# A change to a kernel

A Trainium2 kernel in raw Bass. Each change is traced through the code before it is run; then its result is given, and at the end why.

## The inputs

From the reference program:

~~~python
kernel_name = 'mk_gnn_preln_d4_gnn_r32_a3ace4'
~~~

The reference program's inputs, by name, type and shape:

~~~text
x: float32 [3125, 256]
src: int32 [53125]
dst: int32 [53125]
edge_attr_64: float32 [53125, 64]
edge_type_64: int32 [53125]
L0_gnn_eW1: float32 [576, 512]
L0_gnn_eb1: float32 [512]
L0_gnn_eW2: float32 [512, 256]
L0_gnn_eb2: float32 [256]
L0_gnn_nW1: float32 [512, 512]
L0_gnn_nb1: float32 [512]
L0_gnn_nW2: float32 [512, 256]
L0_gnn_nb2: float32 [256]
L0_gnn_ln_gamma: float32 [256]
L0_gnn_ln_beta: float32 [256]
L1_gnn_query_emb: float32 [256]
L1_gnn_Wq: float32 [256, 256]
L1_gnn_bq: float32 [256]
L1_gnn_Wk: float32 [256, 256]
L1_gnn_bk: float32 [256]
L1_gnn_Wv: float32 [256, 256]
L1_gnn_bv: float32 [256]
L1_gnn_rel_w: float32 [64, 64]
L1_gnn_Wo: float32 [256, 256]
L1_gnn_bo: float32 [256]
L1_gnn_gamma: float32 [256]
L1_gnn_beta: float32 [256]
L2_gnn_Wq: float32 [256, 256]
L2_gnn_bq: float32 [256]
L2_gnn_Wk: float32 [256, 256]
L2_gnn_bk: float32 [256]
L2_gnn_Wv: float32 [256, 256]
L2_gnn_bv: float32 [256]
L2_gnn_We: float32 [64, 256]
L2_gnn_be: float32 [256]
L2_gnn_bias: float32 [256]
L3_gnn_W: float32 [256, 256]
L3_gnn_att_src: float32 [256]
L3_gnn_att_dst: float32 [256]
L3_gnn_bias: float32 [256]
L3_gnn_W_ih: float32 [1024, 256]
L3_gnn_W_hh: float32 [1024, 256]
~~~

## The kernel

This version passes the check below. Parts that the changes do not touch are left out, as marked.

~~~python
import concourse.bass as bass
from concourse import mybir
from contextlib import ExitStack
import numpy as np
F32 = mybir.dt.float32
BF16 = mybir.dt.bfloat16
I32 = mybir.dt.int32
I16 = mybir.dt.int16
ALU = mybir.AluOpType
ACT = mybir.ActivationFunctionType
AX = mybir.AxisListType
P = 128
N_NODES = 3125
N_EDGES = 53125
D = 256
D2 = 2 * D
ED = 64
NB = -(-N_NODES // P)
NL = NB * P
QE = 4
EDGE_P = P
EDGE_C = -(-N_EDGES // EDGE_P)
N_PAD = EDGE_C * EDGE_P
SPAN = 104
COLS = 16
HERE = 4
# ... lines 27 to 30 left out
RING_0 = 4
# ... lines 32 to 39 stand in the diff
BIG = 3.0e38
# ... lines 41 to 47 left out
EROW = ED + 2
WIDE_N, WIDE_K = 4, 4
KEPT_TURNS = 14
KEPT = KEPT_TURNS * P
XROW = D + 4
STEP_ROWS = P * QE
NEAR_STEPS = 128
DUMP_ROW = (NEAR_STEPS + AQ) * STEP_ROWS
SORTED_ROWS = 2 * NEAR_STEPS * STEP_ROWS
BLANK_ROWS = DUMP_ROW // P // 8
# ... lines 58 to 61 left out
    def sb(self, name, shape, dt=F32):
        return self.ctx.enter_context(self.nc.sbuf_tensor(f"{self.name}_{name}", shape, dt))
    def ps(self, name, shape, dt=F32):
        return self.ctx.enter_context(self.nc.psum_tensor(f"{self.name}_{name}", shape, dt))
    def sem(self, name):
        s = self.nc.alloc_semaphore(f"{self.name}_{name}")
        self.sems.append(s)
        return s
# ... lines 70 to 73 left out
    def __init__(self, eng, sem, base=0):
        self.eng, self.sem, self.base, self.n = eng, sem, base, 0
# ... lines 76 to 79 left out
    def put(self, ins):
        self.n += 1
        ins.then_inc(self.sem, 1)
        return self.n
    def until(self, n):
        self.eng.wait_ge(self.sem, self.base + n)
def bc(ap, axis, shape):
    return ap.unsqueeze(axis).broadcast_to(shape)
# ... lines 88 to 92 left out
        ph = Phase(nc, ctx, "first")
        rows = ph.sb("rows", [SPAN, 2, EDGE_C // SPAN, EDGE_P], I32)
# ... lines 95 to 127 left out
                step(dve.tensor_copy(S["src_i"][:, :], ps[0][0:EDGE_P, 0:EDGE_C]))
# ... lines 129 to 139 left out
        last = pe.matmul(ps, S["to_lane"][:, :, h], spread[:, part, h, :, :].rearrange("p b v -> p (b v)"),
                         start=(part == 0 and h == 0), stop=(part == 1 and h == NB - 1))
# ... lines 142 to 144 left out
        self.i, self.S = i, S
        sb = lambda name, shape, dt=F32: ctx.enter_context(nc.sbuf_tensor(f"steps{i}_{name}", shape, dt))
# ... lines 147 to 151 left out
        self.place = sb("place", [P, P])
        self.begun = sb("begun", [NB, P])
# ... lines 154 to 160 left out
        S = self.S
# ... lines 162 to 169 left out
        S, i = self.S, self.i
# ... lines 171 to 177 left out
        step(dve.tensor_scalar(self.values[:, 2, :], S["ones"][0:NB, :], S["iota_p"][0:NB, 0:1], None, ALU.mult))
# ... lines 179 to 185 left out
        S, i, w = self.S, self.i, self.w
# ... lines 187 to 195 left out
        many, less, far = S["many"], self.less, self.far
# ... lines 197 to 217 left out
        ph = Phase(nc, ctx, "order")
# ... lines 219 to 226 left out
        many = flat[:, 6 * D * 13:6 * D * 13 + NL // 2].bitcast(I16)
# ... lines 228 to 301 left out
                step(dve.tensor_scalar(part[:, 1, :, 0], S["ones"][:, 0:NB], S["iota_p"][:, 0:1], None, ALU.mult))
# ... lines 303 to 381 left out
def rank_edges(nc, S, A, steps0, steps1):
# ... lines 383 to 386 left out
    with ExitStack() as ctx:
        ph = Phase(nc, ctx, "rank")
# ... lines 389 to 392 left out
        TILE = P * COLS // 2
        tile = lambda a, dt, rows: S["H"].rearrange("p b f -> p (b f)")[0:rows, a * TILE:(a + 2) * TILE].bitcast(dt).rearrange("p (h n c) -> p h n c", h=2, c=COLS)
# ... lines 395 to 399 left out
        above = ph.sb("above", [EDGE_P, EDGE_C])
        part_i = above[:, :].bitcast(I32)
        zeros = ph.sb("zeros", [P, EDGE_C + 1], BF16)
        place = ph.sb("place", [EDGE_P, EDGE_C])
        dump = ph.sb("dump", [EDGE_P, 1])
        deg = ph.sb("deg", [P, NB])
# ... lines 406 to 412 stand in the diff
        i0 = ph.sb("i0", [P, NB], I32)
        i1 = ph.sb("i1", [P, NB], I32)
        node_w = ph.sb("node_w", [P, NB, 2])
        node_i = ph.sb("node_i", [P, NB, 2], I32)
# ... lines 417 to 420 left out
        big2 = S["big2"].rearrange("p b f -> p (b f)")
        before = big[:, 0:NB * EVEN].bitcast(BF16).rearrange("p (h n t) -> p h n t", h=2, n=NB)
# ... lines 423 to 456 left out
        GROUPS = P // WIDE_K
# ... lines 458 to 463 stand in the diff
        s_row = [s_row0, s_row1]
        cols = lambda t: slice(t * COLS, (t + 1) * COLS)
        CH, CH1 = 19, 11
        with nc.Block() as block:
            @block.sync
            def _(sp):
# ... lines 470 to 475 left out
                with sp.Fori(0, n) as t:
                    hold(sp, s_got[0], wide_uses(t, 0) * (16 * WIDE_K))
                    at = sp.value_load(store_at[0:1, 0:1], min_val=0, max_val=KEPT)
                    for g in range(GROUPS):
                        k = g % WIDE_N
                        hold(sp, s_got[k], wide_uses(t, g) * (16 * WIDE_K))
# ... lines 482 to 487 stand in the diff
                    sp.wait_ge(s_rec1, t + 1)
# ... lines 489 to 494 left out
            def _(pool):
# ... lines 496 to 521 left out
                    hold(pool, s_kept[k], wide_uses(n, 0) * 16)
# ... lines 523 to 529 stand in the diff
                    steps0.find_pe(pe, psF, s_found)
# ... lines 531 to 605 left out
            def _(dve):
# ... lines 607 to 632 left out
# ... lines 633 to 638 stand in the diff
# ... lines 639 to 641 left out
                step(dve.tensor_scalar(part_i, S["src_i"][:, :], 7, None, ALU.logical_shift_right))
# ... lines 643 to 706 left out
                def look_up(t):
# ... lines 708 to 711 left out
                    step(dve.tensor_tensor(look, psL[t % 2][0:EDGE_P, 0:COLS * NB].rearrange("p (c n) -> p c n", n=NB),
# ... lines 713 to 721 stand in the diff
# ... lines 722 to 732 left out
# ... lines 733 to 750 stand in the diff
# ... lines 751 to 753 left out
                    turn(dve.tensor_tensor(quad[:, :], steps1.place[:, :], psF[:, 0:P], ALU.add))
# ... lines 755 to 766 left out
class RowScatter:
    def __init__(self, ph, S, A, first, groups, ring=ROW_RING):
        self.S, self.first, self.groups, self.ring = S, first, groups, ring
        self.row = ph.sb("row_out", [EDGE_P, ring, HERE, SROW])
        self.idx = ph.sb("row_idx", [EDGE_P, ring, HERE], I32)
        self.loaded = [ph.sem(f"row_loaded{k}") for k in range(ring)]
        self.stored = [ph.sem(f"row_stored_{k}") for k in range(ring)]
        self.cleared = ph.sem("rows_cleared")
        self.features = A["edge_all"][:, 0:ED].rearrange("(t p) f -> p t f", p=EDGE_P)
    def clear(self, dve):
        dve.memset(self.row[:, :, :, :], 0.0).then_inc(self.cleared, 1)
    def load_group(self, sp, k, g):
        at = bass.ds((g + self.first) * HERE, HERE)
        sp.dma_start(self.row[:, k, :, 0:ED], self.features[:, at, :]).then_inc(self.loaded[k], 16)
# ... lines 781 to 791 stand in the diff
            out=self.S["sorted_d"][:, :], out_offset=bass.IndirectOffsetOnAxis(ap=self.idx[:, k, j:j + 1], axis=0),
            in_=self.row[:, k, j, :], in_offset=None).then_inc(self.stored[k], 16)
    def some(self, pool, begin, count):
        for i in range(begin, begin + count):
            g, j = i // HERE, i % HERE
            if j == 0:
                pool.wait_ge(self.loaded[g % self.ring], (g // self.ring + 1) * 48)
            self.one(pool, g % self.ring, j)
    def finish(self, pool):
        for k in range(self.ring):
            pool.wait_ge(self.stored[k], len(range(k, self.groups, self.ring)) * HERE * 16)
def shared(nc, ctx):
    S = {}
    def sb(name, shape, dt=F32):
        S[name] = ctx.enter_context(nc.sbuf_tensor(name, shape, dt))
    def dram(name, shape, dt=F32):
        S[name] = nc.dram_tensor(name, shape, dt).ap()
# ... lines 809 to 817 left out
    sb("ones", [P, P])
# ... lines 819 to 831 left out
    sb("place_i", [EDGE_P, EDGE_C], I32)
# ... lines 833 to 845 left out
    def sb(name, shape, dt=F32):
        S[name] = ctx.enter_context(nc.sbuf_tensor(name, shape, dt))
    sb("src_i", [EDGE_P, EDGE_C], I32)
# ... lines 849 to 853 left out
    sb("many", [P, 1])
    S["to_lane"] = S["state"][:, NB * D - P * NB // 2:NB * D].bitcast(BF16).rearrange("p (n h) -> p n h", h=NB)
def uses(t, q, ring):
    return t * (AQ // ring) + (q // ring + 1)
def hold(eng, sem, value):
    eng.wait_ge(sem, value)
    eng.nop(nofuse=True)
# ... lines 861 to 863 left out
    def load(self, ap):
        self.eng.reg_load(self.reg, ap)
    def clear(self):
        self.eng.reg_mov(self.reg, 0)
    def value(self):
        return self.eng.snap(self.reg, min_val=0, max_val=NB - 1)
def rows_of(ap, n):
    return ap.rearrange("(a n) -> a n", a=1).broadcast_to([P, n])
def all_heads(ap, heads):
    return ap.rearrange("p b (h d) -> p b h d", h=heads)
def make_tables(nc, S, A, layer):
    gat = layer == 3
    L = "L3_gnn_" if gat else "L0_gnn_"
    NA = D + 2 if gat else D2
    NO = 0 if gat else D2
    ROW = XROW if gat else D2
    ROWS_OUT = 3
    tab = S[f"tab{layer}"]
    with ExitStack() as ctx:
        ph = Phase(nc, ctx, f"make{layer}")
# ... lines 884 to 899 left out
        psA = [ph.ps(f"psA{i}", [P, 512]) for i in range(2)]
        psB = [ph.ps(f"psB{i}", [P, 512]) for i in range(2)]
        psW = ph.ps("psW", [P, 512])
        s_w, s_v, s_var, s_root, s_wr, s_norm, s_h, s_T, s_hT, s_A, s_B, s_row, s_own, s_dummy, s_wT, s_lr = (
            ph.sem(n) for n in ("weights_loaded", "dve_step", "var_ready", "root_ready", "weights_ready",
                                "norm_ready", "h_ready", "h_turned", "hT_ready", "row_sums", "own_sums",
# ... lines 906 to 912 stand in the diff
            @block.sync
            def _(sp):
                def load(to, of):
                    sp.dma_start(to, of, allow_slow_non_contiguous=True).then_inc(s_w, 16)
# ... lines 917 to 1002 left out
            def _(dve):
# ... lines 1004 to 1029 left out
                for b in range(NB):
# ... lines 1031 to 1043 left out
                    if NO:
                        dve.wait_ge(s_B, b + 1)
                        dve.tensor_tensor(S["big2"][:, b, :], psB[b % 2][:, 0:NO], b_own[:, 0:NO], ALU.add).then_inc(s_own, 1)
        ph.close()
def edge_mlp(nc, S, A):
    with ExitStack() as ctx:
# ... lines 1050 to 1056 stand in the diff
        w_edge = ph.sb("w_edge", [P, D2])
# ... lines 1058 to 1060 left out
        s_rec, s_done, s_feat = ([ph.sem(f"{n}{k}") for k in range(RING_0)] for n in ("rec_loaded", "quad_done", "feat_loaded"))
        s_g = [[ph.sem(f"rows{k}_{h}") for h in range(2)] for k in range(RING_0)]
        s_dense = ph.sem("feat_dense")
        s_far = [ph.sem(f"far_feat_loaded{k}") for k in range(RING_0)]
        s_w, s_degrees, s_v, s_T, s_fT, s_x, s_xr, s_open, s_own = (ph.sem(n) for n in (
# ... lines 1066 to 1068 left out
        far = lambda eng: eng.value_load(S["far_turns"][0:1, 0:1], min_val=1, max_val=(NG_PAD - KEPT) // AQ)
# ... lines 1070 to 1074 left out
        with nc.Block() as block:
            @block.sync
            def _(sp):
                def load(t, q):
                    k = q % RING_0
                    sp.wait_ge(s_done[k], uses(t, q, RING_0))
                    sp.dma_start(rec[:, k, :], S["rec_d0"][:, bass.ds(t * AQ + q, 1), :].rearrange("p a f -> p (a f)")).then_inc(s_rec[k], 16)
# ... lines 1082 to 1189 left out
            def _(dve):
# ... lines 1191 to 1193 left out
                scattered.clear(dve)
                n = turns(dve)
                head = Carried(dve, "edge0_dve_head")
                dve.wait_ge(s_rec[0], 16)
# ... lines 1198 to 1204 stand in the diff
                            hold(dve, s_g[k][h], uses(t, q, RING_0) * 32)
                            both = ring[:, k, 2 * h:2 * h + 2, :]
# ... lines 1207 to 1223 stand in the diff
    a = {n: np.ascontiguousarray(v) for n, v in inputs.items()}
    longer = lambda v, of: np.concatenate([v, np.full((N_PAD - N_EDGES,) + v.shape[1:], of, v.dtype)])
    a["src"], a["dst"] = longer(a["src"], NO_NODE), longer(a["dst"], NO_NODE)
    ends = np.stack([a["src"], longer(a.pop("edge_type_64"), 0)], axis=1)
    a["edge_all"] = np.concatenate([longer(a.pop("edge_attr_64"), 0), ends.view(np.float32)], axis=1)
    return a
class NextTables:
    LAG = 3
    def __init__(self, ph, S, A, layer, Y, gamma, beta):
        self.S, self.A, self.layer, self.Y, self.gamma, self.beta = S, A, layer, Y, gamma, beta
        self.heads = (None, 4, 8)[layer]
        self.L = (None, "L1_gnn_", "L2_gnn_")[layer]
        self.tab = S[f"tab{layer}"]
        sb = lambda n, shape: ph.sb(f"next_{n}", shape)
# ... lines 1238 to 1249 left out
        self.ROWS_OUT = 3
        self.row = sb("row", [P, self.ROWS_OUT, D2])
        self.last_row = S["big2"][0:1, 2:6, D + P:D2]
        self.psT, self.psA, self.psB = (ph.ps(f"next_{n}", [P, 512]) for n in ("psT", "psA", "psB"))
# ... lines 1254 to 1259 left out
    def load(self, sp):
        A, L = self.A, self.L
        chunks = lambda ap: ap.rearrange("(c p) n -> p c n", p=P)
        extra = ((self.qe[:, :], A[L + "query_emb"].rearrange("(c p) -> p c", p=P)) if self.layer == 1
                 else (self.b_edge[:, :], rows_of(A[L + "be"], D)))
        for to, of in ((self.w_row[:, :, 0:D], chunks(A[L + "Wk"])), (self.w_row[:, :, D:D2], chunks(A[L + "Wv"])),
                       (self.w_own[:, :, :], chunks(A[L + "Wq"])), (self.b_row[:, 0:D], rows_of(A[L + "bk"], D)),
                       (self.b_row[:, D:D2], rows_of(A[L + "bv"], D)), (self.b_own[:, :], rows_of(A[L + "bq"], D)), extra):
            sp.dma_start(to, of, allow_slow_non_contiguous=True).then_inc(self.s_w, 16)
# ... lines 1269 to 1291 left out
        S = self.S
# ... lines 1293 to 1302 left out
        X, Y = self.S["X"][:, b, :], self.Y[:, b, :]
# ... lines 1304 to 1317 left out
        S, k = self.S, b % self.ROWS_OUT
# ... lines 1319 to 1343 left out
        to = self.hT[:, b % 2, :, :]
# ... lines 1345 to 1355 left out
    def products(self, pe, b):
# ... lines 1357 to 1361 left out
        if b:
            pe.wait_ge(self.s_own, b)
        pe.matmul(self.psB[:, 0:D], self.hT[:, b % 2, 0, :], self.w_own[:, 0, :], start=True, stop=False)
        pe.matmul(self.psB[:, 0:D], self.hT[:, b % 2, 1, :], self.w_own[:, 1, :], start=False, stop=True).then_inc(self.s_B, 1)
def update_nodes(nc, S, A):
    L = "L0_gnn_"
# ... lines 1368 to 1374 stand in the diff
        aggT = ph.sb("aggT", [P, 2, P])
        upT = ph.sb("upT", [P, 4, P])
# ... lines 1377 to 1390 stand in the diff
        ROUNDS = range(NB + N.LAG)
        with nc.Block() as block:
            @block.sync
            def _(sp):
                chunks = lambda ap: ap.rearrange("(c p) n -> p c n", p=P)
# ... lines 1396 to 1411 stand in the diff
                N.clear_dummy(pool)
                for i in ROUNDS:
                    if i < NB:
                        begin = ROWS_N * i // NB
# ... lines 1416 to 1419 left out
                N.stored(pool)
            @block.scalar
            def _(act):
                def turned(b):
# ... lines 1424 to 1432 stand in the diff
                        last = act.activation(upT[:, c, :], psU[:, c, :], ACT.Relu, bias=nb1[:, c:c + 1])
# ... lines 1434 to 1441 stand in the diff
                        act.wait_ge(N.s_wr, 1)
# ... lines 1443 to 1455 left out
            def _(pe):
                def turn(b):
# ... lines 1458 to 1463 left out
                    last.then_inc(s_T, 1)
                def aggregate(b):
                    pe.wait_ge(s_sT, b + 1)
                    if b:
# ... lines 1468 to 1475 stand in the diff
                    pe.wait_ge(s_mT, b + 1)
# ... lines 1477 to 1480 left out
                    last.then_inc(s_U, 1)
                def down(b):
                    pe.wait_ge(s_uT, b + 1)
# ... lines 1484 to 1493 stand in the diff
                    if i >= N.LAG:
                        N.turn(pe, i - N.LAG)
# ... lines 1496 to 1502 stand in the diff
                        pe.wait_ge(N.s_wr, 1)
# ... lines 1504 to 1509 left out
            @block.vector
# ... lines 1511 to 1523 stand in the diff
                        N.scales(dve, step, i - 2)
                    if i >= N.LAG:
                        N.rows(dve, step, i - N.LAG)
# ... lines 1527 to 1529 left out
def attend(nc, S, A, layer):
# ... lines 1531 to 1533 left out
    with ExitStack() as ctx:
        ph = Phase(nc, ctx, f"edge{layer}")
# ... lines 1536 to 1541 left out
        rest = ph.sb("ring", [P, RING - IN_BIG2, QE, D2])
        ring = [S["big2"].rearrange("p b f -> p (b f)")[:, k * QE * D2:(k + 1) * QE * D2].rearrange("p (s f) -> p s f", f=D2)
                for k in range(IN_BIG2)] + [rest[:, k, :, :] for k in range(RING - IN_BIG2)]
# ... lines 1545 to 1556 left out
        so_far = psS[:, 0:D]
        psX = [ph.ps(f"psX{i}", [P, 2, QE // 2, D]) for i in range(2)]
        s_rec, s_feat, s_g = ([ph.sem(f"{n}{k}") for k in range(RING)] for n in ("rec_loaded", "feat_ready", "rows_loaded"))
        s_w, s_v, s_T, s_fT, s_x, s_xr, s_cat, s_exp, s_wr, s_away, s_open, s_terms, s_acc, s_sum = (ph.sem(n) for n in (
            "weights_loaded", "dve_step", "feat_turned", "featT_ready", "keys_ready", "keys_read",
            "scores_ready", "weights_ready", "w_edge_ready", "types_compared",
            "sums_open", "terms_ready", "sum_written", "sum_ready"))
# ... lines 1564 to 1568 left out
        s_far = [ph.sem(f"far_feat_loaded{k}") for k in range(RING)] if layer == 2 else None
        CH = 7 * AQ
        PRE = 5 + (layer == 1)
        with nc.Block() as block:
            @block.sync
            def _(sp):
                def load(t, q, at):
                    k = q % RING
                    if k == RING - 1:
                        sp.wait_ge(s_acc, t * AQ + (q + 2))
                    else:
                        sp.wait_ge(s_terms, t * (2 * AQ) + (2 * q + 1))
                    sp.dma_start(rec[:, k, :], S[f"rec_d{layer - 1}"][:, bass.ds(at, 1), :].rearrange("p a f -> p (a f)")).then_inc(s_rec[k], 16)
# ... lines 1582 to 1590 stand in the diff
# ... lines 1591 to 1594 left out
                else:
                    steps_of = S["sorted_d"].rearrange("(c p r) f -> p c (r f)", p=P, r=QE)
                    m, near, begin = near_turns(sp), near_begin(sp), far_begin(sp)
                    with nc.Fori(0, m, engines=[sp.engine], hint_back_edge=True) as t:
                        for q in range(AQ):
                            load(t, q, t * AQ + q)
                            load_near(q, (t + near) * AQ + q)
# ... lines 1602 to 1608 stand in the diff
            @block.gpsimd
            def _(pool):
# ... lines 1611 to 1613 left out
                def rows(k):
# ... lines 1615 to 1628 left out
                else:
# ... lines 1630 to 1634 left out
                    with nc.Fori(0, far_turns(pool), engines=[pool.engine], hint_back_edge=True) as t:
                        for q in range(AQ):
                            if q == 0:
                                for a in range(TURNED):
# ... lines 1639 to 1645 stand in the diff
                def copy_features(t, k):
                    act.wait_ge(s_T, t * AQ + (k + 1))
                    act.activation(featT[:, k % 4, :, :], psT[k % 2][:, 0:2 * P].rearrange("p (c n) -> p c n", c=2), ACT.Copy).then_inc(s_fT, 1)
                def condense(t, q):
                    hold(act, s_feat[q % RING], uses(t, q, RING) * 16)
                    act.activation(dense[:, q % 4, :, :], feat[:, q % RING, :, 0:ED], ACT.Copy).then_inc(s_dense, 1)
# ... lines 1652 to 1833 left out
def project_out(nc, S, A):
    L, heads = "L1_gnn_", 4
    with ExitStack() as ctx:
        ph = Phase(nc, ctx, "project")
        Y = S["big2"][:, :, 0:D]
        msgT = ph.sb("msgT", [P, 2, 2, P])
        Wo = ph.sb("Wo", [P, 2, D])
        rows = ph.sb("rows", [P, 3, D])
        rl = ph.sb("rl", [P, NB, heads])
# ... lines 1843 to 1849 stand in the diff
        ROUNDS = range(NB + N.LAG)
        with nc.Block() as block:
            @block.sync
            def _(sp):
                sp.dma_start(Wo[:, :, :], A[L + "Wo"].rearrange("(c p) n -> p c n", p=P)).then_inc(s_w, 16)
                for i, (n, sem) in enumerate((("bo", s_w), ("gamma", s_w_norm), ("beta", s_w_norm))):
# ... lines 1856 to 1933 left out
                        dve.tensor_tensor(Y[:, b, :], psY[b % 2][:, 0:D], S["H"][:, b, :], ALU.add).then_inc(s_y, 1)
# ... lines 1935 to 1949 left out
def share_and_make(nc, S, A):
# ... lines 1951 to 1957 stand in the diff
# ... lines 1958 to 1965 left out
        bias = ph.sb("bias", [P, D])
# ... lines 1967 to 1981 left out
        psA = [ph.ps(f"psA{i}", [P, 512]) for i in range(2)]
# ... lines 1983 to 1990 stand in the diff
        ends = lambda b: S["state"][:, (2 * NB + 2 * b + 1) * D:(2 * NB + 2 * b + 1) * D + NA]
        score = lambda i: S["state"][:, (2 * NB + 2) * D:(4 * NB + 2) * D].rearrange("p (b f) -> p b f", f=D2)[:, :, i]
        with nc.Block() as block:
            @block.sync
            def _(sp):
                sp.dma_start(w_nat[:, :, :], A[L + "W"].rearrange("(c p) n -> p c n", p=P)).then_inc(s_w, 16)
                sp.dma_start(bias[:, :], rows_of(A["L2_gnn_bias"], D)).then_inc(s_bias, 16)
                for i, n in enumerate(("att_src", "att_dst")):
                    sp.dma_start(att[:, :, i], A[L + n].rearrange("(c p) -> p c", p=P), allow_slow_non_contiguous=True).then_inc(s_w, 16)
                sp.wait_ge(s_lr, 1)
                sp.dma_start(tab[DUMMY:DUMMY + 1, :], last_row[:, :]).then_inc(s_dummy, 16)
                sp.wait_ge(s_dummy, 16)
            @block.gpsimd
# ... lines 2004 to 2012 stand in the diff
                                            in_=row[:, b % ROWS_OUT, :], in_offset=None).then_inc(s_scat[b % ROWS_OUT], 16)
                for i in range(ROWS_OUT):
                    pool.wait_ge(s_scat[i], 16 * len(range(i, NB, ROWS_OUT)))
            @block.scalar
            def _(act):
# ... lines 2018 to 2027 left out
                for i in range(NB + 2):
# ... lines 2029 to 2031 left out
                    if 1 <= i < NB + 1:
                        b = i - 1
                        act.wait_ge(s_T, b + 1)
                        act.activation(hT[:, b % 2, :, :], psT[b % 2][:, 0:D].rearrange("p (c n) -> p c n", c=2), ACT.Copy).then_inc(s_hT, 1)
                    if i % G == 2 and i // G + 1 < NB // G:
                        find_root(i // G + 1)
                    if i >= 2:
                        b = i - 2
                        act.wait_ge(s_A, b + 1)
# ... lines 2041 to 2047 stand in the diff
# ... lines 2048 to 2050 left out
                pe.wait_ge(s_w, 48)
# ... lines 2052 to 2060 left out
                def turn(b):
                    pe.wait_ge(s_h, b + 1)
                    if b >= 2:
                        pe.wait_ge(s_hT, b - 1)
                    pe.transpose(psT[b % 2][:, 0:P], S["H"][:, b, 0:P], S["ident"][:, :])
                    pe.transpose(psT[b % 2][:, P:D], S["H"][:, b, P:D], S["ident"][:, :]).then_inc(s_T, 1)
# ... lines 2067 to 2073 stand in the diff
                pe.wait_ge(s_wr, 1)
# ... lines 2075 to 2079 left out
            def _(dve):
# ... lines 2081 to 2086 stand in the diff
                dve.nop().then_inc(s_col, 1)
                dve.wait_ge(s_all, 1)
# ... lines 2089 to 2098 stand in the diff
                def share(g):
                    acc = all_heads(S["big"][:, group(g), D:D2], heads)
                    return step.put(dve.tensor_tensor(acc, acc, bc(sc[:, group(g), :], 3, [P, G, heads, D // heads]), ALU.mult))
                def scales(g):
                    dve.wait_ge(s_root, g + 1)
                    step(dve.reciprocal(rstd[:, group(g)], root[:, group(g)]))
                    dve.scalar_tensor_tensor(shift[:, group(g)], mv[:, group(g), 0], -1.0, rstd[:, group(g)], ALU.mult, ALU.mult).then_inc(s_norm, 1)
                shared = share(0)
# ... lines 2107 to 2113 stand in the diff
                    step(last)
                    for b in range(g * G, (g + 1) * G):
                        last = dve.bn_aggr(mv[:, b, :], parts[:, b, :])
# ... lines 2117 to 2126 stand in the diff
        ph.close()
GATES = (0, 3, 2)
def gate_weights(nc, ctx, S):
    S["gate_bias"] = ctx.enter_context(nc.sbuf_tensor("gate_bias", [P, D], F32))
    S["gate_wT"] = ctx.enter_context(nc.sbuf_tensor("gate_wT", [P, 2, 3 * D], F32))
def gat_edges(nc, S, A):
    ROWS = QE + 1
    L = "L3_gnn_"
    with ExitStack() as ctx:
        ph = Phase(nc, ctx, "edge3")
        w_nat = ph.sb("w_nat", [P, 6, D])
        psW = [ph.ps(f"psW{i}", [P, 512]) for i in range(3)]
        s_w, s_wT, s_wc = (ph.sem(n) for n in ("gate_weights_loaded", "gate_weights_turned", "gate_weights_copied"))
        rec = ph.sb("rec", [P, RING, REC], I32)
        ring = S["big2"].rearrange("p b f -> p (b f)")[:, 0:RING * QE * XROW].rearrange("p (k s f) -> p k s f", k=RING, f=XROW)
# ... lines 2142 to 2264 left out
        ph = Phase(nc, ctx, "gate")
        bias, wT = S["gate_bias"], S["gate_wT"]
# ... lines 2267 to 2274 left out
        psT, psA, psB = ([ph.ps(f"{n}{i}", [P, 512]) for i in range(2)] for n in ("psT", "psA", "psB"))
        s_v, s_n, s_st, s_T, s_hT, s_A, s_g, s_c, s_t, s_res = (ph.sem(n) for n in (
            "dve_step", "normalised", "staged", "turned",
            "turned_copied", "gate_sums", "gates_ready", "cell_ready", "cell_tanh", "result_ready"))
# ... lines 2279 to 2359 left out
                    dve.scalar_tensor_tensor(res[:, b % RES, :], cell[:, b % 2, :], 0.5, S["X"][:, b, :], ALU.mult, ALU.add).then_inc(s_res, 1)
# ... lines 2361 to 2373 left out
        S = shared(nc, ctx)
# ... lines 2375 to 2405 left out
~~~

## The check

Each version is built for the chip and then run in the instruction-level simulator with its race detector on. The run must end, and the outputs must be finite and agree with the reference within bounds. A version can fail by a data race, a semaphore race, a deadlock, NaN or inf, wrong values, a read of memory that it has not written, or a refusal by the build. The simulator fills memory that was never written with NaN and refuses most reads of bytes that still belong to an earlier tile.

## Change 1, to the kernel above

~~~diff
--- before.py
+++ after.py
@@ -32,8 +32,9 @@
 AQ = 8
 RING = 8
 ROW_RING = 5
-MAKE_GROUPS, ROW_TURNS, UPDATE_GROUPS = 12, 11, 57
-PROJECT_GROUPS = EDGE_C // HERE - MAKE_GROUPS - UPDATE_GROUPS - ROW_TURNS
+RANK_GROUPS, MAKE_GROUPS, ROW_TURNS, UPDATE_GROUPS = 9, 12, 11, 48
+PROJECT_GROUPS = EDGE_C // HERE - RANK_GROUPS - MAKE_GROUPS - UPDATE_GROUPS - ROW_TURNS
+RANK_COLS = -(-RANK_GROUPS * HERE // COLS) * COLS
 TURNS_MIN = -(-(-(-N_EDGES // (QE * P))) // AQ)
 NG_PAD = -(-(STEPS_MAX + AQ + P) // P) * P
 DUMMY = NL
@@ -406,7 +407,7 @@
         tot = ph.sb("tot", [P, NB])
         cum = ph.sb("cum", [P, NB])
         first = ph.sb("first", [P, NB])
-        begins = ph.sb("begins", [P, NB, NB])
+        begins = S["H"].rearrange("p b f -> p (b f)")[:, 5 * TILE:5 * TILE + NB * NB].rearrange("p (a b) -> p a b", b=NB)
         lane_b = ph.sb("lane_b", [P, NB], BF16)
         no_far = ph.sb("no_far", [P, 1])
         w0 = ph.sb("w0", [P, NB])
@@ -458,6 +459,8 @@
         wide_uses = lambda t, g: t * (GROUPS // WIDE_N) + (g // WIDE_N + 1)
         s_x, s_spread, s_by_lane, s_lanes, s_turned, s_most, s_at = (ph.sem(n) for n in (
             "x_loaded", "nodes_spread", "lanes_summed", "columns_ready", "columns_turned", "most_ready", "begins_ready"))
+        scattered = RowScatter(ph, S, A, 0, RANK_GROUPS, 3)
+        s_placed = ph.sem("first_places_ready")
         s_n1, s_apart, s_begins = (ph.sem(n) for n in ("source_turns_ready", "begins_apart", "begins_spread"))
         s_hot1, s_found1, s_rec1, s_st1, s_made1 = (ph.sem(n) for n in (
             "source_blocks", "source_values", "sources_ready", "sources_stored", "source_step"))
@@ -482,6 +485,8 @@
                         sp.dma_start(S["feat_d"][:, bass.ds(at + g * WIDE_K, WIDE_K), :], wide[:, k, :, :]).then_inc(s_kept[k], 16)
                     sp.wait_ge(s_rec, t + 1)
                     sp.dma_start(S["rec_d0"][:, bass.ds(t * P, P), :], rec[:, :, :]).then_inc(s_st, 16)
+                sp.wait_ge(s_placed, 1)
+                scattered.load(sp)
                 hold(sp, s_n1, 1)
                 m = steps1.turns(sp)
                 with sp.Fori(0, m) as t:
@@ -523,7 +528,9 @@
                 for b in range(NB):
                     pool.indirect_dma_start(out=S["X"][:, b, :], out_offset=None, in_=A["x"][:, :],
                                             in_offset=bass.IndirectOffsetOnAxis(ap=S["x_row"][:, b:b + 1], axis=0)).then_inc(s_x, 16)
+                scattered.some(pool, 0, RANK_GROUPS * HERE)
                 pool.wait_ge(s_x, 16 * NB)
+                scattered.finish(pool)
             @block.tensor
             def _(pe):
                 def find0():
@@ -633,6 +640,7 @@
                 def one_hot_hi(t):
                     return dve.tensor_tensor(oh_hi[:, t % 2, :, :], number[0:EDGE_P, 0:NB, :], bc(shi[:, t, :], 1, [EDGE_P, NB, COLS]), ALU.is_equal)
                 begin0(step)
+                scattered.clear(dve)
                 step(dve.tensor_copy(src_h[:, :, :], folded(S["src_i"][:, :])))
                 step(dve.tensor_scalar(part_i, S["src_i"][:, :], P - 1, None, ALU.bitwise_and))
                 step(dve.tensor_copy(slo[:, :, :], folded(part_i)))
@@ -713,9 +721,23 @@
                                            oh_hi[:, t % 2, :, :].rearrange("p n c -> p c n"), ALU.mult))
                     dve.nop().then_inc(s_lk, 1)
                     step(dve.tensor_reduce(place[:, cols(t)], look, AX.X, ALU.add))
+                def find_places(own):
+                    to, near, far = S["place_i"][:, own], place[:, own].bitcast(I32), S["src_i"][:, own]
+                    step(dve.tensor_tensor(to, place[:, own], above[:, own], ALU.add))
+                    step(dve.tensor_scalar(near, to, P - 1, 2, ALU.bitwise_and, ALU.logical_shift_left))
+                    step(dve.tensor_scalar(far, to, 7, QE - 1, ALU.logical_shift_right, ALU.bitwise_and))
+                    step(dve.tensor_tensor(near, near, far, ALU.bitwise_or))
+                    step(dve.tensor_scalar(far, to, 9, 9, ALU.logical_shift_right, ALU.logical_shift_left))
+                    step(dve.tensor_tensor(near, near, far, ALU.bitwise_or))
+                    step(dve.tensor_scalar(far, to, 7, None, ALU.logical_shift_right))
+                    step(dve.tensor_scalar(near, near, no_far[:, 0:1], None, ALU.mult))
+                    step(dve.tensor_scalar(far, far, many[:, 0:1], None, ALU.mult))
+                    step(dve.tensor_tensor(to, near, far, ALU.add))
                 low(0)
                 for t in range(MAKE_AT):
                     look_up(t)
+                find_places(slice(0, RANK_COLS))
+                dve.nop().then_inc(s_placed, 1)
                 dve.wait_ge(s_iota, 1)
                 n = steps0.turns(dve)
                 with dve.Fori(0, n) as t:
@@ -733,18 +755,8 @@
                     assert turn.n == CH, turn.n
                 for t in range(MAKE_AT, TURNS):
                     look_up(t)
-                to, near, far = S["place_i"][:, :], place[:, :].bitcast(I32), S["src_i"][:, :]
+                find_places(slice(RANK_COLS, EDGE_C))
                 last_col = S["place_i"][:, EDGE_C - 1:EDGE_C]
-                step(dve.tensor_tensor(to, place[:, :], above[:, :], ALU.add))
-                step(dve.tensor_scalar(near, to, P - 1, 2, ALU.bitwise_and, ALU.logical_shift_left))
-                step(dve.tensor_scalar(far, to, 7, QE - 1, ALU.logical_shift_right, ALU.bitwise_and))
-                step(dve.tensor_tensor(near, near, far, ALU.bitwise_or))
-                step(dve.tensor_scalar(far, to, 9, 9, ALU.logical_shift_right, ALU.logical_shift_left))
-                step(dve.tensor_tensor(near, near, far, ALU.bitwise_or))
-                step(dve.tensor_scalar(far, to, 7, None, ALU.logical_shift_right))
-                step(dve.tensor_scalar(near, near, no_far[:, 0:1], None, ALU.mult))
-                step(dve.tensor_scalar(far, far, many[:, 0:1], None, ALU.mult))
-                step(dve.tensor_tensor(to, near, far, ALU.add))
                 step(dve.tensor_tensor(last_col, last_col, dump[:, :], ALU.add))
                 m = steps1.turns(dve)
                 with dve.Fori(0, m) as t:
@@ -781,11 +793,16 @@
         sp.dma_start(self.row[:, k, :, ED].bitcast(I32), self.S["dst_i"][:, at], allow_slow_non_contiguous=True).then_inc(self.loaded[k], 16)
         sp.dma_start(self.idx[:, k, :], self.S["place_i"][:, at]).then_inc(self.loaded[k], 16)
     def load(self, sp):
+        self.load_first(sp)
+        self.load_more(sp)
+    def load_first(self, sp):
         sp.wait_ge(self.cleared, 1)
-        for g in range(self.groups):
+        for g in range(self.ring):
+            self.load_group(sp, g, g)
+    def load_more(self, sp):
+        for g in range(self.ring, self.groups):
             k = g % self.ring
-            if g >= self.ring:
-                sp.wait_ge(self.stored[k], g // self.ring * (16 * HERE))
+            sp.wait_ge(self.stored[k], g // self.ring * (16 * HERE))
             self.load_group(sp, k, g)
     def one(self, pool, k, j):
         pool.indirect_dma_start(
@@ -906,7 +923,7 @@
                                 "row_ready", "own_ready", "dummy_stored", "w_turned", "dummy_ready"))
         s_scat = [ph.sem(f"row_stored{i}") for i in range(ROWS_OUT)]
         n_loads = 3
-        ROWS_AT, ROWS_N = 0, 0 if gat else MAKE_GROUPS
+        ROWS_AT, ROWS_N = RANK_GROUPS, 0 if gat else MAKE_GROUPS
         ROWS_FIRST = 8
         scattered = RowScatter(ph, S, A, ROWS_AT, ROWS_N) if ROWS_N else None
         with nc.Block() as block:
@@ -1050,7 +1067,7 @@
         ph = Phase(nc, ctx, "edge0")
         rec = ph.sb("rec", [P, RING_0, REC], I32)
         feat = ph.sb("feat", [P, RING_0, QE, EROW])
-        scattered = RowScatter(ph, S, A, MAKE_GROUPS, ROW_TURNS, 1)
+        scattered = RowScatter(ph, S, A, RANK_GROUPS + MAKE_GROUPS, ROW_TURNS, 1)
         dense = ph.sb("dense", [P, 2, QE, ED])
         featT = ph.sb("featT", [P, 2, 2, P])
         ring = ph.sb("ring", [P, RING_0, QE, D2])
@@ -1198,7 +1215,7 @@
                 head.load(rec[0:1, 0, R_BLOCK:R_BLOCK + 1])
                 with nc.Fori(0, n, engines=[dve.engine], hint_back_edge=True) as t:
                     step = Chain(dve, s_v, t * CH)
-                    b_next = head.value()
+                    b_next, summed = head.value(), 0
                     for q in range(AQ):
                         k, b = q % RING_0, b_next
                         for h in range(2):
@@ -1207,17 +1224,24 @@
                             dve.wait_ge(s_x, t * (2 * AQ) + (2 * q + h + 1))
                             dve.tensor_tensor(both, psX[:, 2 * h:2 * h + 2, :], both, ALU.add).then_inc(s_xr, 1)
                             if h == 0 and q:
+                                step.until(summed)
                                 dve.nop().then_inc(s_done[(q - 1) % RING_0], 1)
                             if h and q < AQ - 1:
                                 b_next = block_of(dve, t, q + 1)
                             elif h:
                                 hold(dve, s_rec[0], uses(t, AQ, RING_0) * 16)
                                 head.load(rec[0:1, 0, R_BLOCK:R_BLOCK + 1])
+                            if h:
+                                step.until(summed)
+                                dve.nop(nofuse=True)
                             dve.wait_ge(s_xr, t * (2 * AQ) + (2 * q + h + 3))
                             for s in (2 * h, 2 * h + 1):
                                 to = blk(S["big"], b) if s == QE - 1 else psS[:, :]
                                 so_far = psS[:, :] if s else blk(S["big"], b)
-                                step(dve.scalar_tensor_tensor(to, ring[:, k, s, :], 0.0, so_far, ALU.max, ALU.add))
+                                if s % 2:
+                                    step.until(summed)
+                                summed = step.put(dve.scalar_tensor_tensor(to, ring[:, k, s, :], 0.0, so_far, ALU.max, ALU.add))
+                    step.until(summed)
                     dve.nop().then_inc(s_done[k], 1)
         ph.close()
 def laid_out(inputs):
@@ -1368,7 +1392,7 @@
     with ExitStack() as ctx:
         ph = Phase(nc, ctx, "update")
         ROWS_N = UPDATE_GROUPS * HERE
-        scattered = RowScatter(ph, S, A, MAKE_GROUPS + ROW_TURNS, UPDATE_GROUPS, 2)
+        scattered = RowScatter(ph, S, A, RANK_GROUPS + MAKE_GROUPS + ROW_TURNS, UPDATE_GROUPS, 2)
         Y = S["big2"][:, :, 0:D]
         sumsT = ph.sb("sumsT", [P, 4, P])
         hT = ph.sb("hT", [P, 2, 2, P])
@@ -1377,14 +1401,15 @@
         eW2 = ph.sb("eW2", [P, 4, D])
         nW1 = ph.sb("nW1", [P, 4, D2])
         nW2 = ph.sb("nW2", [P, 4, D])
-        eb2 = S["big2"][0:1, 0:2, D + P:D2]
+        eb2 = ph.sb("eb2", [P, 2])
         nb1 = ph.sb("nb1", [P, 4])
         rows = ph.sb("rows", [P, 3, D])
-        deg_row = S["big2"][0:1, :, D:D + P]
+        degrees = S["big2"][:, :, D:D + P]
         psR = ph.ps("psR", [P, 4, P])
         psU = ph.ps("psU", [P, 4, P])
         psH, psM, psY = (ph.ps(n, [P, 512]) for n in ("psH", "psM", "psY"))
         N = NextTables(ph, S, A, 1, Y, rows[:, 1, :], rows[:, 2, :])
+        s_agg = ph.sem("degrees_loaded")
         s_w, s_w_up, s_w_down, s_w_norm, s_v, s_T, s_sT, s_hT, s_M, s_mT, s_U, s_uT, s_Y, s_y = (
             ph.sem(n) for n in ("weights_loaded", "up_loaded", "down_loaded", "norm_loaded", "dve_step", "turned", "sums_copied", "h_copied", "agg_sums",
                                 "agg_copied", "up_sums", "up_ready", "down_sums", "y_ready"))
@@ -1396,16 +1421,17 @@
                 def load(to, of, sem):
                     sp.dma_start(to, of, allow_slow_non_contiguous=True).then_inc(sem, 16)
                 load(eW2[:, :, :], chunks(A[L + "eW2"]), s_w)
-                load(eb2, A[L + "eb2"].rearrange("(a f n) -> a f n", a=1, n=P), s_w)
-                load(deg_row, S["deg_d"].rearrange("(a b n) -> a b n", a=1, n=P), s_w)
+                load(eb2[:, :], A[L + "eb2"].rearrange("(f p) -> p f", p=P), s_agg)
+                load(degrees, rows_of(S["deg_d"], NL).rearrange("p (b n) -> p b n", n=P), s_agg)
+                scattered.load_first(sp)
                 load(nW1[:, :, :], chunks(A[L + "nW1"]), s_w_up)
                 load(nb1[:, :], A[L + "nb1"].rearrange("(c p) -> p c", p=P), s_w_up)
                 load(nW2[:, :, :], chunks(A[L + "nW2"]), s_w_down)
-                load(rows[:, 0, :], rows_of(A[L + "nb2"], D), s_w_down)
+                load(rows[:, 0, :], rows_of(A[L + "nb2"], D), s_w_norm)
                 load(rows[:, 1, :], rows_of(A[L + "ln_gamma"], D), s_w_norm)
                 load(rows[:, 2, :], rows_of(A[L + "ln_beta"], D), s_w_norm)
                 N.load(sp)
-                scattered.load(sp)
+                scattered.load_more(sp)
                 N.store_dummy(sp)
             @block.gpsimd
             def _(pool):
@@ -1424,9 +1450,6 @@
                     act.wait_ge(s_T, b + 1)
                     act.activation(sumsT[:, :, :], psR[:, :, :], ACT.Copy).then_inc(s_sT, 1)
                     act.activation(hT[:, b % 2, :, :], psH[:, 0:D].rearrange("p (c n) -> p c n", c=2), ACT.Copy).then_inc(s_hT, 1)
-                def aggregate(b):
-                    act.wait_ge(s_M, b + 1)
-                    act.activation(aggT[:, :, :], psM[:, 0:D].rearrange("p (c n) -> p c n", c=2), ACT.Copy).then_inc(s_mT, 1)
                 def up(b):
                     act.wait_ge(s_U, b + 1)
                     for c in range(4):
@@ -1434,8 +1457,6 @@
                     last.then_inc(s_uT, 1)
                 turned(0)
                 for i in ROUNDS:
-                    if i < NB:
-                        aggregate(i)
                     if 2 <= i < NB + 2:
                         N.find_x_root(act, i - 2)
                     if i == N.LAG:
@@ -1468,8 +1489,7 @@
                         pe.wait_ge(s_mT, b)
                     for f in range(2):
                         for c in range(4):
-                            pe.matmul(psM[:, f * P:(f + 1) * P], eW2[:, c, f * P:(f + 1) * P], sumsT[:, c, :], start=(c == 0), stop=False)
-                        last = pe.matmul(psM[:, f * P:(f + 1) * P], eb2[:, f, :], deg_row[:, b, :], start=False, stop=True)
+                            last = pe.matmul(psM[:, f * P:(f + 1) * P], eW2[:, c, f * P:(f + 1) * P], sumsT[:, c, :], start=(c == 0), stop=(c == 3))
                     last.then_inc(s_M, 1)
                 def up(b):
                     pe.wait_ge(s_hT, b + 1)
@@ -1484,10 +1504,10 @@
                     if b:
                         pe.wait_ge(s_y, b)
                     for c in range(4):
-                        pe.matmul(psY[:, 0:D], upT[:, c, :], nW2[:, c, :], start=(c == 0), stop=False)
-                    pe.matmul(psY[:, 0:D], S["ones"][0:1, :], rows[0:1, 0, :], start=False, stop=True).then_inc(s_Y, 1)
+                        last = pe.matmul(psY[:, 0:D], upT[:, c, :], nW2[:, c, :], start=(c == 0), stop=(c == 3))
+                    last.then_inc(s_Y, 1)
                 turn(0)
-                pe.wait_ge(s_w, 48)
+                pe.wait_ge(s_w, 16)
                 for i in ROUNDS:
                     if i < NB:
                         aggregate(i)
@@ -1496,7 +1516,7 @@
                     if i + 1 < NB:
                         turn(i + 1)
                     if i == 1:
-                        pe.wait_ge(s_w_down, 32)
+                        pe.wait_ge(s_w_down, 16)
                     if 1 <= i < NB + 1:
                         down(i - 1)
                     if i == N.LAG:
@@ -1511,13 +1531,30 @@
             def _(dve):
                 scattered.clear(dve)
                 step = Chain(dve, s_v)
+                def aggregate(b):
+                    dve.wait_ge(s_M, b + 1)
+                    if b:
+                        dve.wait_ge(s_U, b)
+                    for f in range(2):
+                        last = dve.scalar_tensor_tensor(aggT[:, f, :], degrees[:, b, :], eb2[:, f:f + 1], psM[:, f * P:(f + 1) * P], ALU.mult, ALU.add)
+                    last.then_inc(s_mT, 1)
+                def residual(b):
+                    return step.put(dve.tensor_tensor(Y[:, b, :], S["H"][:, b, :], rows[:, 0, :], ALU.add))
+                dve.wait_ge(s_agg, 32)
+                aggregate(0)
                 N.prepare(dve, step)
-                dve.wait_ge(s_w_norm, 32)
+                dve.wait_ge(s_w_norm, 48)
+                begun = residual(0)
                 for i in ROUNDS:
+                    if 1 <= i < NB:
+                        aggregate(i)
                     if 1 <= i < NB + 1:
                         b = i - 1
                         dve.wait_ge(s_Y, b + 1)
-                        dve.tensor_tensor(Y[:, b, :], psY[:, 0:D], S["H"][:, b, :], ALU.add).then_inc(s_y, 1)
+                        step.until(begun)
+                        dve.tensor_tensor(Y[:, b, :], psY[:, 0:D], Y[:, b, :], ALU.add).then_inc(s_y, 1)
+                        if i < NB:
+                            begun = residual(i)
                         dve.wait_ge(s_y, b + 1)
                         N.y_stats(dve, step, b)
                     if 2 <= i < NB + 2:
@@ -1582,9 +1619,6 @@
                 def load_near(q, at):
                     sp.dma_start(feat[:, q % RING, :, :].rearrange("p s f -> p (s f)"),
                                  steps_of[:, bass.ds(at, 1), :].rearrange("p a f -> p (a f)")).then_inc(s_feat[q % RING], 16)
-                def pass_on(t, q):
-                    hold(sp, s_far[q % RING], uses(t, q, RING) * 16)
-                    sp.nop().then_inc(s_feat[q % RING], 16)
                 n = turns(sp)
                 if layer == 1:
                     with nc.Fori(0, n, engines=[sp.engine], hint_back_edge=True) as t:
@@ -1602,7 +1636,6 @@
                     with nc.Fori(0, far_turns(sp), engines=[sp.engine], hint_back_edge=True) as t:
                         for q in range(AQ):
                             load(t + m, q, (t + begin) * AQ + q)
-                            pass_on(t, q)
                     for q in range(AHEAD):
                         load(n, q, q)
                         load_near(q, q)
@@ -1639,7 +1672,8 @@
                                     far_features(t, t + m, a)
                             if q + TURNED < AQ:
                                 far_features(t, t + m, q + TURNED)
-                            hold(pool, s_feat[q % RING], uses(t + m, q, RING) * 16)
+                            hold(pool, s_far[q % RING], uses(t, q, RING) * 16)
+                            pool.nop().then_inc(s_feat[q % RING], 16)
                             rows(q % RING)
             @block.scalar
             def _(act):
@@ -1843,7 +1877,7 @@
         psT = [ph.ps(f"psT{i}", [P, 512]) for i in range(2)]
         psY = [ph.ps(f"psY{i}", [P, 512]) for i in range(2)]
         ROWS_N = PROJECT_GROUPS * HERE
-        scattered = RowScatter(ph, S, A, MAKE_GROUPS + UPDATE_GROUPS + ROW_TURNS, PROJECT_GROUPS)
+        scattered = RowScatter(ph, S, A, RANK_GROUPS + MAKE_GROUPS + UPDATE_GROUPS + ROW_TURNS, PROJECT_GROUPS)
         N = NextTables(ph, S, A, 2, Y, rows[:, 1, :], rows[:, 2, :])
         s_w, s_w_norm, s_v, s_n, s_T, s_mT, s_Y, s_y = (ph.sem(n) for n in (
             "weights_loaded", "norm_loaded", "dve_step", "normalised", "turned", "turned_copied", "out_sums", "y_ready"))
@@ -1951,7 +1985,8 @@
     heads, L = 8, "L3_gnn_"
     G = 5
     NA = D + 2
-    ROWS_OUT = 3
+    ROWS_OUT = 6
+    LATE = 15
     tab = S["tab3"]
     with ExitStack() as ctx:
         ph = Phase(nc, ctx, "share")
@@ -1983,8 +2018,8 @@
         s_bias, s_w, s_v, s_mx, s_mt, s_col, s_all, s_d, s_e, s_l, s_z, s_wT, s_wr = (ph.sem(n) for n in (
             "bias_loaded", "weights_loaded", "dve_step", "max_ready", "max_turned", "col_ready", "max_spread", "diff_ready",
             "exp_ready", "sum_ready", "sum_spread", "w_turned", "weights_ready"))
-        s_zero, s_xb, s_var, s_root, s_norm, s_h, s_T, s_hT, s_A, s_row, s_own, s_lr, s_dummy = (ph.sem(n) for n in (
-            "rows_cleared", "bias_added", "var_ready", "root_ready", "norm_ready", "h_ready", "h_turned", "hT_ready",
+        s_zero, s_late, s_var, s_root, s_norm, s_h, s_T, s_hT, s_A, s_row, s_own, s_lr, s_dummy = (ph.sem(n) for n in (
+            "rows_cleared", "late_own_ready", "var_ready", "root_ready", "norm_ready", "h_ready", "h_turned", "hT_ready",
             "row_sums", "row_ready", "own_ready", "dummy_ready", "dummy_stored"))
         s_scat = [ph.sem(f"row_stored{i}") for i in range(ROWS_OUT)]
         group = lambda g: slice(g * G, (g + 1) * G)
@@ -2004,9 +2039,6 @@
             def _(pool):
                 pool.memset(last_row[:, :], 0.0).then_inc(s_lr, 1)
                 pool.memset(row[:, :, :], 0.0).then_inc(s_zero, 1)
-                pool.wait_ge(s_bias, 16)
-                for b in range(NB):
-                    pool.tensor_tensor(S["X"][:, b, :], S["X"][:, b, :], bias[:, :], ALU.add).then_inc(s_xb, 1)
                 for b in range(NB):
                     pool.wait_ge(s_row, b + 1)
                     pool.indirect_dma_start(out=tab[:, :], out_offset=bass.IndirectOffsetOnAxis(ap=S["lane_i"][:, b, 0:1], axis=0),
@@ -2041,7 +2073,8 @@
                         if b >= ROWS_OUT:
                             act.wait_ge(s_scat[b % ROWS_OUT], 16 * (b // ROWS_OUT))
                         act.activation(row[:, b % ROWS_OUT, 0:D + 1], psA[b % 2][:, 0:D + 1], ACT.Copy).then_inc(s_row, 1)
-                        act.activation(ends(b), psA[b % 2][:, 0:NA], ACT.Copy).then_inc(s_own, 1)
+                        if b < LATE:
+                            act.activation(ends(b), psA[b % 2][:, 0:NA], ACT.Copy).then_inc(s_own, 1)
             @block.tensor
             def _(pe):
                 pe.wait_ge(s_mx, 1)
@@ -2067,7 +2100,11 @@
                 def products(b):
                     pe.wait_ge(s_hT, b + 1)
                     if b >= 2:
-                        pe.wait_ge(s_own, b - 1)
+                        pe.wait_ge(s_row, b - 1)
+                        if b - 2 < LATE:
+                            pe.wait_ge(s_own, b - 1)
+                        else:
+                            pe.wait_ge(s_late, b - 1 - LATE)
                     pe.matmul(psA[b % 2][:, 0:NA], hT[:, b % 2, 0, :], w_row[:, 0, :], start=True, stop=False)
                     pe.matmul(psA[b % 2][:, 0:NA], hT[:, b % 2, 1, :], w_row[:, 1, :], start=False, stop=True).then_inc(s_A, 1)
                 turn(0)
@@ -2081,6 +2118,9 @@
                 step = Chain(dve, s_v)
                 step(dve.tensor_reduce(mx[:, :], S["m"][:, :, 0:heads].rearrange("p b h -> p h b"), AX.X, ALU.max))
                 dve.nop().then_inc(s_mx, 1)
+                def add_bias(g):
+                    X = S["X"][:, group(g), :]
+                    return step.put(dve.tensor_tensor(X, X, bc(bias[:, :], 1, [P, G, D]), ALU.add))
                 dve.wait_ge(s_mt, 1)
                 step(dve.tensor_reduce(mcol[:, :], psC[0:heads, 0:P], AX.X, ALU.max))
                 step(dve.tensor_scalar(mcols[:, :], S["ones"][0:heads, :], mcol[:, 0:1], None, ALU.mult))
@@ -2089,10 +2129,14 @@
                 step(dve.tensor_copy(mall[:, :], psC[:, P:P + heads]))
                 step(dve.tensor_tensor(sc[:, :, :], S["m"][:, :, 0:heads], bc(mall[:, :], 1, [P, NB, heads]), ALU.subtract))
                 dve.nop().then_inc(s_d, 1)
+                dve.wait_ge(s_bias, 16)
+                add_bias(0)
+                add_bias(1)
                 dve.wait_ge(s_e, 1)
                 step(dve.tensor_tensor(ls[:, :, :], S["l"][:, :, 0:heads], sc[:, :, :], ALU.mult))
                 step(dve.tensor_reduce(lsum[:, :], ls[:, :, :].rearrange("p b h -> p h b"), AX.X, ALU.add))
                 dve.nop().then_inc(s_l, 1)
+                add_bias(2)
                 dve.wait_ge(s_z, 1)
                 step(dve.reciprocal(rz[:, :], psC[:, 2 * P:2 * P + heads]))
                 step(dve.tensor_tensor(sc[:, :, :], sc[:, :, :], bc(rz[:, :], 1, [P, NB, heads]), ALU.mult))
@@ -2107,7 +2151,6 @@
                 for g in range(NB // G):
                     X = S["X"][:, group(g), :]
                     step.until(shared)
-                    dve.wait_ge(s_xb, (g + 1) * G)
                     step(dve.tensor_tensor(X, X, S["big"][:, group(g), D:D2], ALU.add))
                     for b in range(g * G, (g + 1) * G):
                         last = dve.bn_stats(parts[:, b, :], S["X"][:, b, :])
@@ -2117,10 +2160,16 @@
                     step(last)
                     dve.tensor_scalar(mv[:, group(g), 1], mv[:, group(g), 1], EPS, None, ALU.add).then_inc(s_var, 1)
                     if g + 1 < NB // G:
+                        if g + 1 > 2:
+                            add_bias(g + 1)
                         shared = share(g + 1)
                     scales(g)
                 step(dve.memset(S["l"][:, :, :], 1.0))
-                dve.wait_ge(s_own, NB)
+                for b in range(LATE, NB):
+                    dve.wait_ge(s_A, b + 1)
+                    dve.tensor_copy(ends(b), psA[b % 2][:, 0:NA]).then_inc(s_late, 1)
+                dve.wait_ge(s_late, NB - LATE)
+                dve.wait_ge(s_own, LATE)
                 step(dve.tensor_copy(S["adst"][:, :], score(1)))
                 step(dve.tensor_tensor(term[:, :], score(0), score(1), ALU.add))
                 step(dve.scalar_tensor_tensor(S["m"][:, :, 0], term[:, :], 0.2, term[:, :], ALU.mult, ALU.max))
~~~

### Trace

1. Hunks in order.
- Constants: `RANK_GROUPS` 9, `UPDATE_GROUPS` 48, `RANK_COLS`.
- Rank: `begins` moves into `S["H"]`; `RowScatter` (ring 3) and `s_placed` are added; SP loads; Pool scatters; DVE clears; `find_places` is split by columns.
- `RowScatter.load` is split into `load_first` and `load_more`; later phases shift their first group.
- `edge_mlp`: `step(...)` becomes `step.put` plus `step.until(summed)`.
- `update_nodes`: `eb2` is [P,2], `degrees` covers 128 partitions, `aggregate` moves from ACT to DVE, the K=1 matmuls go, `residual` is added, semaphore counts change.
- `attend`: `pass_on` moves from SP to Pool.
- `share_and_make`: `ROWS_OUT` 6, the bias add moves from Pool to DVE, late `ends(b)` copies go to DVE through `s_late`.

2. Counts. `EDGE_C` = ceil(53125/128) = 416, so 104 groups. Project keeps 104-9-12-48-11 = 24. The first groups are 0, 9, 21, 32 and 80: they tile 0..103 exactly. `RANK_COLS` = 3*16 = 48, above the 36 columns loaded in rank.

3. Rank ring. Groups 0,1,2 load after `cleared`. Group 3 waits `stored[0]` >= 64, which is four scatters of 16. Group 8 waits `stored[2]` >= 128. Pool waits `loaded` at 48, 96, 144. `finish` waits 3*4*16 = 192 per slot. These agree, and every ring in use is no larger than its group count.

4. Can rank deadlock? SP reaches `sp.wait_ge(s_placed, 1)` after the steps0 loop, while DVE signals it before entering that loop. Pool's scatter follows its x gathers and needs only SP's loads; SP's `load_more` needs only Pool's scatters. No printed Pool wait there needs the steps1 loop. No cycle.

5. `find_places(slice(0, 48))` writes `place_i`, `place` and `src_i` in columns 0..47; the second call touches 48..415. SP's DMA reads `place_i` 0..35, and `last_col` is column 415. The bytes are disjoint. The last chained step precedes the `s_placed` nop. Whether `MAKE_AT` is at least 3, and whether `above`, `no_far` and `many` are ready by then, lies in omitted lines, as does the blanking of `sorted_d`.

6. `begins` in H: floats 5120..5744 of 6400. Tiles span `a * TILE:(a + 2) * TILE` with TILE 1024; the values of a are left out. It fits H's bounds; overlap cannot be settled here.

7. `edge_mlp`, q=0: s=0 reads the block and writes `psS`; s=1 first does `step.until(summed)`. At h=1 an `until` covers s=1 before s=2, and the odd test covers s=2 before s=3. At q=1,h=0 `until(summed)` covers s=3 before `s_done` and before s=0 reads a possibly equal block. The end-of-turn `until` covers the loop edge. The sums still put 32 increments a turn. The dependency chain is whole.

8. `update_nodes` values. `psM` is feature by node. `degrees[:, b, :]` times `eb2[:, f:f + 1]` plus `psM` is the former K=1 outer product. One PSUM input, fp32 output to SBUF: legal. `degrees` occupies columns D..D+P of `big2`; Y has 0..D and `last_row` has D+P..D2, so they are disjoint.

9. Counts there. `s_agg` gets two DMAs and is waited at 32; `s_w` one, 16; `s_w_down` one, 16; `s_w_norm` three, 48. Each wait is the full total.

10. Removing ACT's wait on `s_M` raises a question: may `turned(b+1)` overwrite `sumsT` while PE still reads it? ACT waits `s_T` >= b+2, raised by `turn(i + 1)`, after `aggregate(i)` on PE. Matmuls complete in program order according to the Trainium skill's TensorE page, so the reads are over. For `aggT`, DVE has `dve.wait_ge(s_U, b)`; for `psM`, PE has `pe.wait_ge(s_mT, b)`.

11. Order of rounds. DVE `aggregate(0)` needs only `s_agg` and PE's first aggregate. DVE `aggregate(1)` needs `up(0)`, which needs `s_mT` 1, already given. Middle round 12 needs `s_U` 12 from PE round 11, whose `down(10)` needs ACT's `s_uT` 11 and the earlier `s_y`. Last, b=24 needs `s_U` 24. No cycle in the printed waits. `residual(i)` writes Y before use, and `step.until(begun)` guards the in-place add.

12. `attend`. Could SP's `load_near` increments on `s_feat` mix with Pool's nop? SP's following `load(n, q, q)` waits for `s_terms` of the previous slot use, whose terms depend on ACT having passed `s_feat`. Pool's nop follows `hold(pool, s_far[...])`, at the same count SP used. The sequence stays ordered as far as the printed waits go; the opening counts are omitted.

13. `share_and_make` bias. `add_bias(0..2)` are put before `share(0)`, and `add_bias(3)` before `share(3)`; `step.until(shared)` therefore covers each before X is read. `dve.wait_ge(s_bias, 16)` covers the load. With `ROWS_OUT` 6, ACT at b=6 waits `s_scat[0]` >= 16; at b=24, 64.

14. `psA` reuse. Products(2): `s_row` 1, `s_own` 1. Products(16): `s_own` 15. Products(17): `s_row` 16, `s_late` 1. Products(24): `s_row` 23, `s_late` 8. DVE reaches late copies after `scales(4)`; ACT's `find_root(4)` runs at i=17, before its own wait for `s_A` 16, and PE reaches turn(16) without any late copy. So no deadlock. `ends` reads wait `s_late` 10 and `s_own` 15.

15. For b=15..24 both ACT (`row`) and DVE (`ends`) read `psA[b % 2]` after only `s_A` >= b+1. Nothing orders these two reads. Both only read, so no data depend on the order, and PE's next write waits for both. On silicon the Trainium skill's PSUM page says reads against reads on one bank and quadrant also raise a collision and can return wrong data. The check is a simulator race detector; whether it counts two reads is not shown.

16. Weighing: every printed write is ordered against its readers and every count closes. The riskiest new access is the paired ACT/DVE read of `psA` from b=15; its data hazard is closed by `pe.wait_ge(s_row, b - 1)` with `pe.wait_ge(s_late, b - 1 - LATE)`, while the read-read bank overlap stays open and is the leading failure route (B). Next comes rank's early scatter, resting on omitted lines. The forecast is a pass, with moderate confidence.

Verdict before the run: it passes the check (chance of passing: 62 in 100).

### Result

The version failed with a data race.

~~~text
PsumBankConflict: PSUM bank conflict (core 0): DVE READ(share_psA1) and the earlier Activation READ(share_psA1) both use PSUM bank 6, partitions 0-31, and nothing orders them: the earlier instruction is Activation instruction #2492 and engine DVE is only synchronized with Activation instructions through #2491.
Prior Instruction I-19129 : ACT Activation wait:S[share_row_stored3]>=32 out=[dt.float32@share_row_set+780:[[1560, 128], [1, 257]]] in=[dt.float32@share_psA1_set:[[512, 128], [1, 257]], 0, 1, 0] func=ActivationFunctionType.Copy  update:S[share_row_ready]++1
Current Instruction I-19566 : DVE TensorCopy wait:S[share_row_sums]>=16 out=[dt.float32@state_set+20736:[[38784, 128], [1, 258]]] in=[dt.float32@share_psA1_set:[[512, 128], [1, 258]]]  update:S[share_late_own_ready]++1
~~~

## Trying a fix

Step 15 found this pair. `share_row_sums` >= 16 gives b = 15, hence `psA[1]`, bank 6; ACT #2492 copies its `row`, while DVE is synchronized only through #2491. The late copy must wait for that row's `s_row`; `products` already orders later PE writes.

~~~diff
--- before.py
+++ after.py
@@ -2168,4 +2168,5 @@
                 for b in range(LATE, NB):
                     dve.wait_ge(s_A, b + 1)
+                    dve.wait_ge(s_row, b + 1)
                     dve.tensor_copy(ends(b), psA[b % 2][:, 0:NA]).then_inc(s_late, 1)
                 dve.wait_ge(s_late, NB - LATE)
~~~

Each late copy now follows ACT's read of the same bank, and ACT's next read there follows `s_A`, which PE raises only after `s_late`. `s_row` is raised by ACT alone, one per block, so `b + 1` names the right copy. That row needs no late copy of its own block, so no cycle shows in the printed waits. Left-out PE and ACT lines, or a later fault in `gat_edges`, remain the risk. Chance of passing: 88 in 100.

The patched version passed the check.

The run confirms that ordering the two readers of `psA[b % 2]` clears the conflict and closes no cycle; the patched version was not run on a chip. The patch cures the fault. It gives up only the overlap of ACT's `row` copy and DVE's `ends(b)` copy of one block; the late copies stay on DVE. The kept wait on `s_A` is now implied by `s_row`. No other printed place shows the same slip.

## Why change 1 failed

The rule that decides is the check's: two engines may not use one PSUM bank and 32-partition quadrant unordered, reads included. The Trainium skill's PSUM page has it for the hardware too, where colliding readers mostly get wrong data, so a chip is harmed whenever the two reads overlap. Before the change both copies ran on ACT, in one queue.

The trace in hindsight. Step 15 reached the exact place and gave the right rule, but first excused the pair: "Both only read, so no data depend on the order". It treated the simulator's view of two reads as unknown, and the run reports such a pair as a bank conflict. Step 16 leaned on `pe.wait_ge(s_row, b - 1)` and `pe.wait_ge(s_late, b - 1 - LATE)`. Those order PE's next write after the readers and say nothing of ACT against DVE. It named B as the leading route yet forecast a pass.

The printed hunk was enough: moving `ends(b)` to DVE for b >= `LATE` left only `s_A` in front of it. Step 15 also said that both engines read after only `s_A`; ACT waits for `s_scat[b % ROWS_OUT]` as well, which can hold its read back towards DVE's. The counts of step 14 recount correctly, and the same counts still close in the patched version, which passed.

To carry over. When one of two reads of a PSUM bank moves to the other engine of ScalarE and VectorE, look for a wait, or a chain of waits, that puts one read after the other; a common wait on the matmul does not order them, and read against read in one bank and quadrant is a conflict.
